# A change to a kernel

A Trainium2 kernel in raw Bass. Each change is traced through the code before it is run; then its result is given, and at the end why.

## The inputs

The reference program's inputs, by name, type and shape:

~~~text
x: float32 [2, 1024, 256]
ctx_1024: float32 [2, 77, 256]
mask_BxS2_bk0: bool [2, 77]
g_xattn: float32 [1]
g_ffn: float32 [1]
L0_xattn_W: float32 [256, 256]
L0_xattn_b: float32 [256]
L0_ffn_w_router: float32 [256, 8]
L0_ffn_fc1_w: float32 [8, 256, 512]
L0_ffn_fc2_w: float32 [8, 256, 256]
L0_ffn_gate_w: float32 [256, 512]
L0_ffn_up_w: float32 [256, 512]
L0_ffn_down_w: float32 [512, 256]
~~~

## The kernel

This version passes the check below. Parts that the changes do not touch are left out, as marked.

~~~python
import concourse.bass as bass
from concourse import mybir
from contextlib import ExitStack
F32 = mybir.dt.float32
F32R = mybir.dt.float32r
BF16 = mybir.dt.bfloat16
I32 = mybir.dt.int32
U8 = mybir.dt.uint8
ALU = mybir.AluOpType
ACT = mybir.ActivationFunctionType
X = mybir.AxisListType.X
P = 128
B, S, D = 2, 1024, 256
J = 77
E, I = 8, 256
F = 512
TOK = B * S
NT = TOK // P
TB = S // P
NG = 8
GT = NT // NG
GN = GT * P
K = D // P
FC = F // P
NS = 4
SN = TOK // NS
ST = SN // P
UNITS = NS * FC
REGION = TOK + P
PAD_ROW = E * REGION
ROW = D + 4
N_TILES = (2 * TOK + E * (P - 1)) // P
# ... lines 33 to 35 left out
SCH = 6
WCH = 3 * E
CHUNKS = SCH + WCH
SLOTS = 4
LOADS = 8
SMALL = 2 + K + K * E
# ... lines 42 to 52 stand in the diff
    parts = nc.dram_tensor("parts", [2 * TOK, D], F32).ap()
    x_v = x.rearrange("b (p t) d -> b p t d", t=TB)
    out_v = out.rearrange("b (p t) d -> b p t d", t=TB)
    parts_v = parts.rearrange("(k b p t) d -> k b p t d", k=2, b=B, t=TB)
    with ExitStack() as ctx:
# ... lines 58 to 60 left out
        def sb(name, shape, dt=F32):
            n = 1
            for d in shape[1:]:
                n *= d
            n *= 2 if dt is BF16 else 1 if dt is U8 else 4
            h = at_byte(name, shape, dt, here[0])
            here[0] += (n + 31) // 32 * 32
            return h
# ... lines 69 to 77 left out
        acc = sb("acc", [P, NT, D])
        hrows_at = here[0]
        hrows = sb("hrows", [P, NT, ROW])
# ... lines 81 to 85 left out
        act_hi = sb("act_hi", [P, 2, 512], F32R)
        act_lo = sb("act_lo", [P, 2, 512], F32R)
# ... lines 88 to 111 left out
        m_xt_hi = at_byte("m_xt_hi", [P, 2, D], F32R, ht_hi_at)
        m_xt_lo = at_byte("m_xt_lo", [P, 2, D], F32R, ht_hi_at + 2048)
# ... lines 114 to 116 left out
        ident = sb("ident", [P, P])
        ones = sb("ones", [P, P], BF16)
        before = sb("before", [P, P], BF16)
# ... lines 120 to 147 left out
        slotf = sb("slotf", [P, 2, HT])
        slot = sb("slot", [P, NH, 2, HT], I32)
        e_m8 = sb("e_m8", [P, E])
        e_reg = sb("e_reg", [P, E])
        tix = sb("tix", [P, N_TILES])
# ... lines 153 to 155 left out
        cnti = sb("cnti", [P, 3, E], I32)
        cum = sb("cum", [P, 5, E])
        turns_f = sb("turns_f", [P, 2, SLOTS])
        turns_i = sb("turns_i", [P, 2, SLOTS], I32)
# ... lines 160 to 167 stand in the diff
        dst = sb("dst", [P, N_TILES], I32)
        w_t = sb("w_t", [P, N_TILES])
        pad_rows = sb("pad_rows", [P, ROW])
# ... lines 171 to 183 stand in the diff
        x_in = [sem(f"x_in{g}") for g in range(NG)]
        small_in, wt_in, yT_in, y_in, mask_in = (sem(n) for n in ("small_in", "wt_in", "yT_in", "y_in", "mask_in"))
        chunk_in = [sem(f"chunk_in{i}") for i in range(CHUNKS // 2)]
        tile_in = [sem(f"tile_in{i}") for i in range(LOADS)]
        part_out = [sem(f"part_out{i}") for i in range(SLOTS)]
        low_in = [sem(f"low_in{g}") for g in range(NS)]
        high_in = [sem(f"high_in{g}") for g in range(NS)]
        def after(eng, name, value):
            if not (isinstance(value, int) and value <= 0):
                eng.wait_ge(s[name], value)
# ... lines 194 to 199 left out
        def batch_of(g):
            return g // (NG // B)
        def chunk_bufs(i):
            c = ORDER[i]
            raw_, hi_, lo_ = (sw_raw, sw_hi, sw_lo) if c < SCH else (ew_raw, ew_hi, ew_lo)
# ... lines 205 to 215 stand in the diff
        block = ctx.enter_context(nc.Block())
        @block.sync
        def _(sp):
            def load_x(g):
                b, t = g // (NG // B), GT * (g % (NG // B))
                sp.dma_start(acc[:, GT * g:GT * g + GT, :], x_v[b, :, t:t + GT, :]).then_inc(x_in[g], 16)
            load_x(0)
            sp.dma_start(sm[:], small).then_inc(small_in, 16)
            sp.dma_start(mrow[:], mask).then_inc(mask_in, 16)
            load_x(1)
            sp.wait_ge(x_in[0], 16)
            for g in range(2, NG):
                load_x(g)
            for i in range(0, CHUNKS, 2):
                c = ORDER[i]
                to = sw_raw[:, c:c + 2, :] if c < SCH else ew_raw[:, c - SCH:c - SCH + 2, :]
                sp.dma_start(to, chunks[c:c + 2].rearrange("c p n -> p c n")).then_inc(chunk_in[i // 2], 16)
            after(sp, "const_r", 6)
            sp.dma_start(rows[PAD_ROW:PAD_ROW + P, :], pad_rows[:]).then_inc(s["pads"], 16)
            after(sp, "tb", 2)
            for e in range(E):
                c = sp.value_load(cnti[0:1, 0, e:e + 1], min_val=0, max_val=TOK)
# ... lines 238 to 244 stand in the diff
                off = sp.value_load(t_off[0:1, t:t + 1], min_val=0, max_val=PAD_ROW)
                sp.dma_start(hrows[:, t % LOADS, :], rows[bass.ds(off, P), :]).then_inc(tile_in[t % LOADS], 16)
            for part, landed, buf in ((0, low_in, low_buf), (1, high_in, high_buf)):
                least = (TOK if part == 0 else 2 * TOK) // P // SLOTS
                n = [sp.value_load(turns_n[0:1, part, p:p + 1], min_val=16 * least, max_val=16 * N_TILES)
                     for p in range(SLOTS)]
                for p in range(SLOTS):
                    sp.wait_ge(part_out[p], n[p])
                for g in range(NS):
                    b, t = g // (NS // B), ST * (g % (NS // B))
                    sp.dma_start(buf[:, ST * g:ST * g + ST, :], parts_v[part, b, :, t:t + ST, :])\
# ... lines 256 to 261 stand in the diff
        @block.gpsimd
        def _(pool):
            pool.memset(ident[:], 0.0).then_inc(s["const_i"], 1)
            pool.memset(half[:], -0.5).then_inc(s["const_m"], 1)
            pool.wait_ge(s["const_i"], 1)
            pool.affine_select(out=ident[:], in_=ident[:], compare_op=ALU.not_equal, fill=1.0, base=0,
# ... lines 268 to 270 left out
            def rstd(which, sl, ve, mv, nm, rs):
                n = sl.stop - sl.start
                pool.tensor_scalar(ve[:, sl], mv[:, sl, 1], EPS, None, ALU.add).then_inc(s["pre" + which], 1)
                pool.tensor_scalar(nm[:, sl], mv[:, sl, 0], -1.0, None, ALU.mult).then_inc(s["pre" + which], 1)
# ... lines 275 to 280 left out
            def norm_first(g):
                after(pool, "rstd1", g + 1)
                after(pool, "xt_ps", g - 1)
                for j in range(GT):
                    i = GT * g + j
                    pool.tensor_scalar(xn[g % 2][:, j, :], acc[:, i, :], nm1[:, i:i + 1], rs1[:, i:i + 1],
                                       ALU.add, ALU.mult).then_inc(s["xn_ready"], 1)
            def rstd_second(g):
# ... lines 289 to 292 left out
                pool.tensor_tensor(out=nb2[:, sl], in0=nm2[:, sl], in1=rs2[:, sl], op=ALU.mult).then_inc(s["rstd2"], 1)
# ... lines 294 to 308 left out
            pool.memset(pad_rows[:, 0:D], 0.0).then_inc(s["const_r"], 1)
            pool.memset(pad_rows[:, D:D + 1], NOWHERE).then_inc(s["const_r"], 1)
            pool.memset(pad_rows[:, D + 1:ROW], 0.0).then_inc(s["const_r"], 3)
            def weigh(h):
                sl = slice(HT * h, HT * h + HT)
                after(pool, "picked", h + 1)
                pool.tensor_tensor(out=low_first[:, sl], in0=idx[:, 0, sl], in1=idx[:, 1, sl], op=ALU.subtract)\
                    .then_inc(s["wts"], 1)
                pool.tensor_tensor(out=wsm[:, 1, sl], in0=mx[:, 0, sl], in1=mx[:, 1, sl], op=ALU.subtract)\
                    .then_inc(s["wts"], 1)
                pool.wait_ge(s["wts"], 6 * h + 2)
                pool.tensor_scalar(i_low[:, sl], low_first[:, sl], 0.0, float(E), ALU.min, ALU.add).then_inc(s["wts"], 1)
                pool.tensor_scalar(wsm[:, 0, sl], low_first[:, sl], 0.0, 2.0, ALU.is_lt, ALU.mult).then_inc(s["wts"], 1)
                pool.wait_ge(s["wts"], 6 * h + 4)
                pool.tensor_tensor(out=hrows[:, sl, D + 1], in0=i_low[:, sl], in1=idx[:, 1, sl], op=ALU.add)\
                    .then_inc(s["fields"], 1)
                pool.tensor_scalar(wsm[:, 0, sl], wsm[:, 0, sl], -1.0, None, ALU.add).then_inc(s["wts"], 1)
                pool.wait_ge(s["wts"], 6 * h + 5)
                pool.tensor_tensor(out=wsm[:, 2, sl], in0=wsm[:, 0, sl], in1=wsm[:, 1, sl], op=ALU.mult)\
                    .then_inc(s["wts"], 1)
            def weight_fields(h):
                sl = slice(HT * h, HT * h + HT)
                after(pool, "tg_half", 2)
                after(pool, "w_tanh", h + 1)
                pool.tensor_scalar(hrows[:, sl, D + 2], wsm[:, 3, sl], tgh[:, 0:1], tgh[:, 0:1], ALU.mult, ALU.add)\
                    .then_inc(s["fields"], 1)
                pool.tensor_scalar(hrows[:, sl, D + 3], wsm[:, 3, sl], tgh[:, 1:2], None, ALU.mult)\
                    .then_inc(s["fields"], 1)
            def scatter(h, n0, n1):
                after(pool, "h_ready", HT * (h + 1))
                after(pool, "fields", 3 * (h + 1))
                after(pool, "const_r", 6)
                after(pool, "slots", h + 1)
                for n in range(n0, n1):
                    k, i = n % 2, n // 2
                    pool.indirect_dma_start(
                        out=rows, out_offset=bass.IndirectOffsetOnAxis(ap=slot[:, h, k, i:i + 1], axis=0),
                        in_=hrows[:, HT * h + i, :], in_offset=None, bounds_check=PAD_ROW - 1, oob_is_err=False,
# ... lines 347 to 352 stand in the diff
                    norm_first(t + 1)
                if 0 <= t - 2 < NG:
                    rstd_second(t - 2)
# ... lines 356 to 370 stand in the diff
                pool.indirect_dma_start(
                    out=parts, out_offset=bass.IndirectOffsetOnAxis(ap=dst[:, t:t + 1], axis=0),
                    in_=y_out[:, t % SLOTS, :], in_offset=None, bounds_check=2 * TOK - 1, oob_is_err=False,
                ).then_inc(part_out[t % SLOTS], 16)
        @block.scalar
        def _(a):
            a.dma_start(wt[:], W_t).then_inc(wt_in, 16)
            a.dma_start(yT[:], ctx_t).then_inc(yT_in, 16)
            a.dma_start(y_sb_[:], ctx_in).then_inc(y_in, 16)
            def hi(out_, in_, name):
# ... lines 381 to 390 stand in the diff
            hi(wr[:, :, 0:E], wr_raw, "wr_h")
            def context_relu():
                after(a, "yp_ps", 1)
                for o in range(K):
                    a.activation(yp[:, o, :], bank[7][:, o * B * J:(o + 1) * B * J], ACT.Relu, bias=bcol[:, o:o + 1])\
                        .then_inc(s["yp_r"], 1)
            def copy_xt(g):
                after(a, "xt_ps", g + 1)
                after(a, "xp_ps", K * (g - 1))
                hi(xt[g % 2][:], bank[0][:], "xt")
# ... lines 401 to 425 left out
            def silu(n):
                after(a, "gate_ps", n + 1)
                after(a, "act_l", n - 1)
                a.activation(act[:, n % 2, :], GU[n % 2][0][:], ACT.Silu).then_inc(s["sil"], 1)
            def silu_hi(n):
                after(a, "prod", n + 1)
                after(a, "dn_ps", n - 1)
                hi(act_hi[:, n % 2, :], act[:, n % 2, :], "act_h")
            def weight_tanh(h):
                sl = slice(HT * h, HT * h + HT)
                after(a, "wts", 6 * (h + 1))
                a.activation(wsm[:, 3, sl], wsm[:, 2, sl], ACT.Tanh, scale=0.5).then_inc(s["w_tanh"], 1)
            done = 0
            for t in range(NG):
# ... lines 440 to 451 left out
                for i in range(done, done + chunks_at(t)):
                    cut_hi(i)
                done += chunks_at(t)
# ... lines 455 to 457 left out
            silu(0)
            copy_eT(NG - 1)
            norm_second(NG - 2)
            turn_h(NG - 2)
# ... lines 462 to 474 stand in the diff
                    weight_tanh(1)
                for i in range(i, min(i + 3, CHUNKS)):
                    cut_hi(i)
                i = min(i + 1, CHUNKS)
                silu_hi(n)
# ... lines 480 to 486 stand in the diff
                a.activation(act[:, p, 0:I], M_H[p][:, 0:I], ACT.Silu).then_inc(s["m_sil"], 1)
# ... lines 488 to 494 stand in the diff
                if t >= SLOTS:
                    a.wait_ge(part_out[t % SLOTS], 16 * (t // SLOTS))
                a.activation(y_out[:, t % SLOTS, :], M_Y[p][:, 0:D], ACT.Identity, scale=w_t[:, t:t + 1])\
# ... lines 498 to 513 stand in the diff
                if t + 2 < N_TILES:
                    m_x(t + 2, t % 2)
                m_y(t - 2, t % 2)
# ... lines 517 to 539 stand in the diff
        def _(v):
            TT, TS, STT = v.tensor_tensor, v.tensor_scalar, v.scalar_tensor_tensor
            def lo(out_, in_, hi_, name):
                return TT(out_, in_, hi_.bitcast(F32), ALU.subtract).then_inc(s[name], 1)
            def stats_first(g):
                v.wait_ge(x_in[g], 16)
                for j in range(GT):
                    v.bn_stats(st1[:, GT * g + j, :], acc[:, GT * g + j, :]).then_inc(s["stats1"], 1)
                v.wait_ge(s["stats1"], GT * g + GT)
                for j in range(GT):
                    ins = v.bn_aggr(mv1[:, GT * g + j, :], st1[:, GT * g + j, :])
                ins.then_inc(s["mean1"], 1)
            def softmax_in(g):
                after(v, "sc_ps", g + 1)
                after(v, "eT_ps", g - 1)
                TT(s_in[g % 2][:], bank[2][:, 0:GT * J].rearrange("p (t j) -> p t j", t=GT),
                   bc_mid(mbias[:, batch_of(g), :], GT), ALU.add).then_inc(s["sc_in"], 1)
# ... lines 557 to 559 left out
            def softmax_out(g):
# ... lines 561 to 564 left out
                TS(s_coef[:, sl], s_inv[:, sl], tg[:, 0:1], None, ALU.mult).then_inc(s["coef"], 1)
            def residual(g):
                after(v, "mt_ps", g + 1)
                after(v, "coef", g + 1)
                for j in range(GT):
                    i = GT * g + j
                    STT(out=acc[:, i, :], in0=bank[4][:, j * D:j * D + D], scalar=s_coef[:, i:i + 1], in1=acc[:, i, :],
                        op0=ALU.mult, op1=ALU.add).then_inc(s["resid"], 1)
            def stats_second(g):
                for j in range(GT):
                    after(v, "resid", GT * g + j + 1)
                    v.bn_stats(st2[:, GT * g + j, :], acc[:, GT * g + j, :]).then_inc(s["stats2"], 1)
                after(v, "stats2", GT * g + GT)
                for j in range(GT):
                    ins = v.bn_aggr(mv2[:, GT * g + j, :], st2[:, GT * g + j, :])
                ins.then_inc(s["mean2"], 1)
# ... lines 581 to 584 left out
            def product(n):
                after(v, "sil", n + 1)
                after(v, "up_ps", n + 1)
                TT(act[:, n % 2, :], act[:, n % 2, :], GU[n % 2][1][:], ALU.mult).then_inc(s["prod"], 1)
            def product_lo(n):
                after(v, "act_h", n + 1)
                after(v, "dn_ps", n - 1)
                lo(act_lo[:, n % 2, :], act[:, n % 2, :], act_hi[:, n % 2, :], "act_l")
            def add_down(g):
                after(v, "dn_ps", FC * g + FC if g < NS - 1 else 0)
                for j in range(ST):
                    i = ST * g + j
                    if g == NS - 1:
                        after(v, "last_ps", j // 2 + 1)
                    STT(out=acc[:, i, :], in0=BD[g][j // 2][:, (j % 2) * D:(j % 2) * D + D], scalar=tg[:, 1:2],
                        in1=acc[:, i, :], op0=ALU.mult, op1=ALU.add).then_inc(s["dn_added"], 1)
# ... lines 601 to 603 left out
            TS(mbias[:], mrow[:], -BIG, None, ALU.mult).then_inc(s["mask_b"], 1)
# ... lines 605 to 607 left out
            TS(tgh[:, 0:1], tg[:, 1:2], 0.5, None, ALU.mult).then_inc(s["tg_half"], 1)
            TS(tgh[:, 1:2], tg[:, 1:2], -1.0 / TOK, None, ALU.mult).then_inc(s["tg_half"], 1)
            n = {"rt": 0, "tb": 0}
            def then(ins, name="rt"):
                ins.then_inc(s[name], 1)
                n[name] += 1
                v.wait_ge(s[name], n[name])
# ... lines 615 to 618 left out
            def top(h, k):
                sl = slice(HT * h, HT * h + HT)
                then(v.tensor_reduce(mx[:, k, sl], lg[:], X, ALU.max))
                then(TT(qa[:], lg[:], bc_last(mx[:, k, sl], E), ALU.is_equal))
                then(TT(qa[:], qa[:], bc_mid(e_m8[:], HT), ALU.mult))
                then(v.tensor_reduce(idx[:, k, sl], qa[:], X, ALU.min))
                then(TT(oh[:, k], bc_mid(e_m8[:], HT), bc_last(idx[:, k, sl], E), ALU.is_equal))
            def first_choice(h):
                after(v, "lg_read", h + 1)
                then(TT(lg[:], lgx[:, :, 0:E], lgx[:, :, E:2 * E], ALU.add))
                top(h, 0)
            def second_choice(h):
                sl = slice(HT * h, HT * h + HT)
                then(STT(out=lg[:], in0=oh[:, 0], scalar=-BIG, in1=lg[:], op0=ALU.mult, op1=ALU.add))
                top(h, 1)
                TT(pick[:, sl, :], oh[:, 0], oh[:, 1], ALU.add).then_inc(s["picked"], 1)
            def slots(h, ps):
                after(v, "rank_ps", h + 1)
                rk = ps[:, 0:HT * E].rearrange("p (t e) -> p t e", e=E)
                TT(place[:], rk, bc_mid(e_reg[:], HT), ALU.add).then_inc(s["placed"], 1)
                after(v, "placed", h + 1)
                then(TT(q[:].rearrange("p k t e -> p k (t e)"), oh[:].rearrange("p k t e -> p k (t e)"),
                        bc_mid(place[:].rearrange("p t e -> p (t e)"), 2), ALU.mult))
# ... lines 642 to 651 stand in the diff
                    stats_second(t - 2)
                if 0 <= t - 1:
                    if t == 1:
# ... lines 655 to 657 left out
                    stats_first(2 * t + 2)
                    stats_first(2 * t + 3)
                if 0 <= t - 1:
# ... lines 661 to 666 stand in the diff
            stats_second(NG - 2)
            softmax_in(NG - 1)
            turn_h(NG - 3)
            first_choice(0)
            second_choice(0)
# ... lines 672 to 681 stand in the diff
            product(2)
            product_lo(2)
            read_logits(1)
            first_choice(1)
            product(3)
            second_choice(1)
            product_lo(3)
            cut_later(3)
            product(4)
# ... lines 691 to 699 stand in the diff
            v.wait_ge(s["tb"], 1)
            then(v.tensor_copy(cnti[:, 0, :], cnt[:]), "tb")
            then(TS(cnti[:, 1, :], cnt[:], float(P - 1), None, ALU.add), "tb")
            then(TS(cnti[:, 2, :], cnti[:, 1, :], 7, None, ALU.arith_shift_right), "tb")
            then(v.tensor_copy(cum[:, 0, :], cnti[:, 2, :]), "tb")
            product(6)
            for i, d in enumerate((1, 2, 4)):
                v.tensor_copy(cum[:, i + 1, 0:d], cum[:, i, 0:d]).then_inc(s["tb"], 1)
                n["tb"] += 1
                then(TT(cum[:, i + 1, d:E], cum[:, i, d:E], cum[:, i, 0:E - d], ALU.add), "tb")
            for k in range(2):
                TS(turns_f[:, k, :], down3[:], cum[:, 3, E - 2 + k:E - 1 + k], None, ALU.add).then_inc(s["tb"], 1)
            n["tb"] += 2
            product_lo(6)
            cut_later(6)
            v.wait_ge(s["tb"], n["tb"])
            then(v.tensor_copy(turns_i[:], turns_f[:]), "tb")
            TS(turns_n[:], turns_i[:], 2, 4, ALU.arith_shift_right, ALU.logical_shift_left).then_inc(s["tiles_known"], 1)
# ... lines 718 to 725 stand in the diff
            v.memset(cmp9b[:, :, E], float(PAD_ROW)).then_inc(s["tb"], 1)
            n["tb"] += 1
            then(STT(out=cmp9b[:, :, 0:E], in0=bc_last(tix[:], E), scalar=float(P), in1=bc_mid(cum[:, 2, :], N_TILES),
                     op0=ALU.mult, op1=ALU.add), "tb")
            product_lo(7)
            cut_later(7)
            then(TT(cmp9[:], bc_mid(e9[:], N_TILES), bc_last(t_exp[:], E + 1), ALU.is_equal), "tb")
            then(TT(cmp9b[:], cmp9b[:], cmp9[:], ALU.mult), "tb")
            then(v.tensor_reduce(t_offf[:], cmp9b[:], X, ALU.add), "tb")
            v.tensor_copy(t_off[:], t_offf[:]).then_inc(s["tiles_known"], 1)
            for u in range(8, U0 - 1):
                product(u)
                if u % FC == 1:
                    add_down(u // FC - 1)
                cut_later(u)
# ... lines 741 to 747 stand in the diff
                TS(dst_tmp[:, t:t + 1], hrows[:, i, D + 1:D + 2], t_exp[:, t:t + 1], float(TOK),
                   ALU.not_equal, ALU.mult).then_inc(s["dst_t"], 1)
                after(v, "dst_t", t + 1)
                TT(dst[:, t:t + 1], dst_tmp[:, t:t + 1], hrows[:, i, D:D + 1], ALU.add).then_inc(s["dst_f"], 1)
                STT(out=w_t[:, t:t + 1], in0=dst_tmp[:, t:t + 1], scalar=hrows[:, i, D + 3:D + 4],
                    in1=hrows[:, i, D + 2:D + 3], op0=ALU.mult, op1=ALU.add).then_inc(s["w_f"], 1)
            def m_prod(t, p):
                after(v, "m_sil", t + 1)
# ... lines 756 to 773 stand in the diff
            for t in range(2, N_TILES):
                m_prod(t, t % 2)
                m_a(t - 1, 1 - t % 2)
                if t + 2 < N_TILES:
                    m_x(t + 2, t % 2)
                    m_dst(t + 2)
            m_a(N_TILES - 1, (N_TILES - 1) % 2)
            def add_low(g):
                sl = slice(ST * g, ST * g + ST)
                v.wait_ge(low_in[g], 16)
                after(v, "dn_added", ST * min(g + 1, NS - 1))
                TT(acc[:, sl, :], acc[:, sl, :], low_buf[:, sl, :], ALU.add).then_inc(s["low_added"], 1)
            def add_high(g):
                sl = slice(ST * g, ST * g + ST)
                v.wait_ge(high_in[g], 16)
                after(v, "low_added", g + 1)
                TT(acc[:, sl, :], acc[:, sl, :], high_buf[:, sl, :], ALU.add).then_inc(s["done"], 1)
# ... lines 791 to 809 stand in the diff
        def _(pe):
            both = lambda h, l, *ix: (h[ix], l[ix])
            full_ = slice(None)
            def mm3(ps, lhs, rhs, n, first=True, last=True, lone=True):
                i, total, ins = 0, 3 * n, None
                for k in range(n):
                    (lh, ll), (rh, rl) = lhs(k), rhs(k)
                    for a, b in ((lh, rh), (lh, rl), (ll, rh)):
                        ins = pe.matmul(ps, a, b, start=first and i == 0, stop=last and i == total - 1,
                                        skip_group_check=not lone)
                        i += 1
                return ins
            after(pe, "const_i", 2)
            for _ in range(14):
                pe.matmul(bank[2][:, 0:P], ident[:], ident[:], start=True, stop=True)
            pe.wait_ge(wt_in, 16)
            pe.wait_ge(yT_in, 16)
            for o in range(K):
                for k in range(K):
                    ins = pe.matmul(bank[7][:, o * B * J:(o + 1) * B * J], wt[:, k, o * P:o * P + P], yT[:, k, :],
                                    start=k == 0, stop=k == K - 1)
            ins.then_inc(s["yp_ps"], 1)
            def turn_x(g):
                after(pe, "xn_ready", GT * (g + 1))
                after(pe, "xt", g)
                for k in range(K):
                    for j in range(GT):
                        ins = pe.transpose(bank[0][:, k * GN + j * P:k * GN + j * P + P],
                                           xn[g % 2][:, j, k * P:(k + 1) * P], ident[:])
                ins.then_inc(s["xt_ps"], 1)
            def project(g):
                after(pe, "xt", g + 1)
                after(pe, "xp", K * g)
                for o in range(K):
                    for k in range(K):
                        ins = pe.matmul(BP[o][:, 0:GN], wt[:, k, o * P:o * P + P], xt[g % 2][:, k, :],
                                        start=k == 0, stop=k == K - 1)
                    ins.then_inc(s["xp_ps"], 1)
            def scores(g):
# ... lines 849 to 851 left out
                for j in range(GT):
                    for k in range(K):
                        ins = pe.matmul(bank[2][:, j * J:(j + 1) * J], xp[g % 2][:, k, j * P:j * P + P],
                                        yp[:, k, b * J:(b + 1) * J], start=k == 0, stop=k == K - 1)
                ins.then_inc(s["sc_ps"], 1)
            def turn_e(g):
                after(pe, "sc_exp", GT * (g + 1))
                after(pe, "eT", g)
                for j in range(GT):
                    ins = pe.transpose(bank[3][0:J, j * P:(j + 1) * P], s_in[g % 2][:, j, :], ident[:])
                ins.then_inc(s["eT_ps"], 1)
            def matched(g):
# ... lines 864 to 866 left out
                for j in range(GT):
                    ins = pe.matmul(bank[4][:, j * D:j * D + D], eT[g % 2][:, j * P:j * P + P], y_sb_[:, b, :],
                                    start=True, stop=True)
                ins.then_inc(s["mt_ps"], 1)
            def turn_h(g):
                after(pe, "h_ready", GT * (g + 1))
                after(pe, "ht_l", g)
                for k in range(K):
                    for j in range(GT):
                        ins = pe.transpose(bank[5][:, k * GN + j * P:k * GN + j * P + P],
                                           hrows[:, GT * g + j, k * P:(k + 1) * P], ident[:])
                ins.then_inc(s["hT_ps"], 1)
            def router(g):
                after(pe, "ht_l", g + 1)
                for j in range(GT):
                    i = GT * g + j
                    at_ = i * 2 * E
                    for k in range(K):
                        pe.matmul(bank[6][:, at_:at_ + 2 * E], ht_hi[:, k, i * P:(i + 1) * P], wr[:, k, :],
                                  start=k == 0, stop=False, skip_group_check=True)
                        ins = pe.matmul(bank[6][:, at_:at_ + E], ht_lo[:, k, i * P:(i + 1) * P], wr[:, k, 0:E],
                                        start=False, stop=k == K - 1, skip_group_check=True)
                ins.then_inc(s["lg_ps"], 1)
            def rank(h, ps):
                after(pe, "picked", h + 1)
                last = h == NH - 1
                here_ = HT * h
                pe.matmul(ps[:, 0:HT * E], before[:], pick[:, here_:here_ + HT, :].rearrange("p t e -> p (t e)"),
                          start=True, stop=False, skip_group_check=True)
                for j in range(here_ + HT if last else HT - 1):
                    t0 = max(0, j + 1 - here_)
                    t1 = HT + 1 if last else HT
                    ins = pe.matmul(ps[:, t0 * E:t1 * E].rearrange("p (t e) -> p t e", e=E), ones[:],
                                    bc_mid(pick[:, j, :], t1 - t0), start=False, stop=t1 == t0 + 1,
                                    skip_group_check=True)
                ins.then_inc(s["rank_ps"], 1)
            def gate_up(n):
                g, f = n // FC, n % FC
                after(pe, "ht_l", (SN // GN) * (g + 1))
                after(pe, "chunk_lp", 4)
                after(pe, "prod", n - 1)
                for ps, c, name in ((GU[n % 2][0], 0, "gate_ps"), (GU[n % 2][1], 2, "up_ps")):
                    mm3(ps[:], lambda k: both(sw_hi, sw_lo, full_, c + k, slice(f * P, f * P + P)),
                        lambda k: both(ht_hi, ht_lo, full_, k, slice(g * SN, (g + 1) * SN)), K).then_inc(s[name], 1)
            def down(n):
# ... lines 912 to 923 stand in the diff
                              lambda k: both(sw_hi, sw_lo, full_, 4 + f // 2, slice((f % 2) * D, (f % 2) * D + D)),
                              1, first=f == 0 and j % 2 == 0, last=f == FC - 1, lone=False)
                    if n == UNITS - 1 and j % 2 == 1:
                        ins.then_inc(s["last_ps"], 1)
                if n < UNITS - 1:
                    ins.then_inc(s["dn_ps"], 1)
# ... lines 930 to 951 left out
            gate_up(0)
            after(pe, "lg_read", 1)
            router(NG - 4)
            turn_e(NG - 1)
            router(NG - 3)
# ... lines 957 to 965 stand in the diff
            after(pe, "resid", NT)
            after(pe, "placed", 1)
            down(0)
            router(NG - 1)
            for n in range(3, U0 - 1):
                gate_up(n)
                down(n - 2)
                if n == 5:
                    rank(1, bank[5])
# ... lines 975 to 983 stand in the diff
                                      max_val=E - 1, skip_runtime_bounds_check_because="t_w is held to 0..E-1")
            def weights(e, c, lo_, hi_):
                return tuple(at(w, 3 * e + c)[:, lo_:hi_] for w in (ew_hi, ew_lo))
# ... lines 987 to 1004 stand in the diff
                after(pe, "y_sb", t - 1)
                mm3(M_Y[p][:, 0:D], lambda k: both(act_hi, act_lo, full_, p, slice(k * P, k * P + P)),
                    lambda k: weights(e, 2, k * D, k * D + D), K).then_inc(s["y2_ps"], 1)
# ... lines 1008 to 1037 stand in the diff
                    m_up(t + 1, 1 - p, e[t + 1])
            m_turn_a(N_TILES - 1, (N_TILES - 1) % 2)
            for t in (N_TILES - 2, N_TILES - 1):
                m_down(t, t % 2, e[t])
            after(pe, "m_prod", N_TILES)
            gate_up(U0)
# ... lines 1044 to 1054 stand in the diff
    from concourse import mybir as _mybir
    from concourse.bass_utils import run_bass_kernel_spmd as _run
    get = lambda name: _np.ascontiguousarray(inputs[name])
# ... lines 1058 to 1064 left out
    down = lambda a: a.reshape(-1, 2, P, D).transpose(0, 2, 1, 3).reshape(-1, P, 512)
    fc1, fc2 = get("L0_ffn_fc1_w"), get("L0_ffn_fc2_w")
    ew = _np.concatenate([fc1.reshape(E, K, P, 512), down(fc2).reshape(E, 1, P, 512)], axis=1).reshape(WCH, P, 512)
    arrays = {
        "x": get("x"),
        "ctx_t": by_part(ctx.transpose(2, 0, 1).reshape(D, B * J)),
        "ctx": ctx.transpose(1, 0, 2),
        "mask": _np.broadcast_to(get("mask_BxS2_bk0")[None], (P, B, J)),
# ... lines 1073 to 1083 left out
~~~

## The check

Each version is built for the chip and then run in the instruction-level simulator with its race detector on. The run must end, and the outputs must be finite and agree with the reference within bounds. A version can fail by a data race, a semaphore race, a deadlock, NaN or inf, wrong values, a read of memory that it has not written, or a refusal by the build. The simulator fills memory that was never written with NaN and refuses most reads of bytes that still belong to an earlier tile. The race detector takes semaphore waits and drains, with what follows from them, as order. Queue order serves between TensorE's matmuls and transposes, except in the row-tile case below; on another engine it does not order a compute instruction's write after an earlier compute instruction's read, whatever the distance. It also counts as data races, when nothing orders them, two engines on one PSUM bank and 32-partition quadrant, reads included; two matmuls from different row tiles of one tiling mode into one bank and quadrant; and two Pool instructions in which different Q7 cores both read or both write the same 16 partitions, the cores being counted from each operand's start partition. A wait on an engine's compute instruction covers its earlier compute instructions. Most reads of SBUF or PSUM bytes last written under another tensor's name are refused, padding included.

## Change 1, to the kernel above

~~~diff
--- before.py
+++ after.py
@@ -42,11 +42,11 @@
 NH = 2
 HT = NT // NH
 IN_A = 8
-HELD = FC
+HELD = 2
 U0 = UNITS - HELD
-LATE_E = 3
-LATE = range(SCH + 3 * (E - LATE_E) - 4, CHUNKS - 4)
-LATER = {3: 1, 4: 1, 5: 2, 6: 1, 7: 1, 8: 2, 9: 2, 10: 3}
+BY_DVE = range(IN_A, IN_A + 5)
+MID = range(IN_A + 5, IN_A + 7)
+LATER = {3: 1, 4: 1, 5: 1, 6: 1, 7: 1, 8: 2, 9: 2, 10: 3, 11: 2, 12: 1}
 ORDER = list(range(SCH + 8)) + list(range(SCH + 12, CHUNKS)) + list(range(SCH + 8, SCH + 12))
 def build(nc, x, ctx_t, ctx_in, mask, small, W_t, chunks, out):
     rows = nc.dram_tensor("rows", [PAD_ROW + P, ROW], F32).ap()
@@ -160,8 +160,6 @@
         turns_n = sb("turns_n", [P, 2, SLOTS], I32)
         t_exp = sb("t_exp", [P, N_TILES])
         t_w = sb("t_w", [P, N_TILES], I32)
-        t_needf = sb("t_needf", [P, N_TILES])
-        t_need = sb("t_need", [P, N_TILES], I32)
         t_off = sb("t_off", [P, N_TILES], I32)
         t_offf = sb("t_offf", [P, N_TILES])
         dst_tmp = sb("dst_tmp", [P, N_TILES])
@@ -171,13 +169,13 @@
         assert here[0] <= 229376, here[0]
         bank = [ctx.enter_context(nc.psum_tensor(f"bank{i}", [P, 512], F32)) for i in range(8)]
         GU = ((bank[0], bank[1]), (bank[2], bank[3]))
-        BD = ((bank[4], bank[7]), (bank[5], bank[6]), (bank[4], bank[7]), (bank[4], bank[7]))
+        BD = ((bank[4], bank[7]), (bank[4], bank[7]), (bank[5], bank[6]), (bank[4], bank[7]))
         BP = (bank[1], bank[7])
-        M_H, M_Y, M_A, M_X = (bank[0], bank[1]), (bank[4], bank[7]), (bank[2], bank[3]), (bank[5], bank[6])
+        M_H, M_Y, M_A, M_X = (bank[0], bank[1]), (bank[5], bank[6]), bank[3], bank[2]
         names = """const_i const_c const_r const_m stats1 mean1 pre1 rstd1 xn_ready yp_ps yp_r tanh_g tg_half mask_b wr_h wr_l
             xt_ps xt xp_ps xp sc_ps sc_in sc_max sc_exp eT_ps eT mt_ps s_inv coef resid stats2 mean2 pre2 pow2 rstd2 h_ready
             hT_ps ht_h ht_l lg_ps lg_read rt picked rank_ps placed wts w_sign w_tanh fields slots scattered pads tb tiles_known
-            chunk_h chunk_lp chunk_lv gate_ps up_ps sil prod act_h act_l dn_ps dn_added
+            chunk_h chunk_lp chunk_lv gate_ps up_ps chunk_hv sil prod act_h act_l dn_ps dn_added
             xT_ps xT_h xT_l h1_ps m_sil m_prod aT_ps aT_h aT_l y2_ps y_sb dst_t dst_f w_f
             low_added done last_ps outs""".split()
         s = {n: sem(n) for n in names}
@@ -205,11 +203,12 @@
             c = c if c < SCH else c - SCH
             return raw_[:, c, :], hi_[:, c, :], lo_[:, c, :]
         def by_pool(i):
-            return i < IN_A or i in LATE
+            return i < IN_A or i in MID
         def chunks_at(slot_):
             return 1 if 1 <= slot_ <= IN_A else 0
         def cut_lo(eng, i):
-            after(eng, "chunk_h", i + 1)
+            if i not in BY_DVE:
+                after(eng, "chunk_h", i + 1 if i < IN_A else i + 1 - len(BY_DVE))
             raw_, hi_, lo_ = chunk_bufs(i)
             eng.tensor_tensor(out=lo_, in0=raw_, in1=hi_.bitcast(F32), op=ALU.subtract)\
                 .then_inc(s["chunk_lp" if by_pool(i) else "chunk_lv"], 1)
@@ -238,7 +237,7 @@
                 sp.dma_start(rows[bass.ds(c + e * REGION, P), :], pad_rows[:]).then_inc(s["pads"], 16)
             after(sp, "pads", 16 * (E + 1))
             after(sp, "scattered", 16 * 2 * NT)
-            after(sp, "tiles_known", 4)
+            after(sp, "tiles_known", 3)
             for t in range(N_TILES):
                 after(sp, "xT_ps", t - LOADS + 1)
                 after(sp, "w_f", t - LOADS + 1)
@@ -256,6 +255,10 @@
                         .then_inc(landed[g], 16)
             for p in range(SLOTS):
                 sp.wait_ge(part_out[p], 16 * ((N_TILES + SLOTS - 1 - p) // SLOTS))
+            for g in range(NS - 1):
+                after(sp, "done", g + 1)
+                b, t = g // (NS // B), ST * (g % (NS // B))
+                sp.dma_start(out_v[b, :, t:t + ST, :], acc[:, ST * g:ST * g + ST, :]).then_inc(s["outs"], 16)
             after(sp, "dn_added", TOK // P)
             sp.dma_start(out_v[B - 1, :, TB - 2:TB, :], acc[:, NT - 2:NT, :]).then_inc(s["outs"], 16)
             after(sp, "outs", 16 * (NS + 1))
@@ -347,6 +350,8 @@
                     ).then_inc(s["scattered"], 16)
             done = 0
             for t in range(NG + 2):
+                if t == NG + 1:
+                    weigh(0)
                 if t in (1, 2, 3):
                     rstd_first(2 * t, 2 * t + 2)
                 if 2 <= t + 1 < NG:
@@ -356,15 +361,16 @@
                 for i in range(done, done + chunks_at(t)):
                     cut_lo(pool, i)
                 done += chunks_at(t)
-            weigh(0)
             weight_fields(0)
-            scatter(0, 0, HT)
+            scatter(0, 0, 6)
+            cut_lo(pool, MID[0])
+            scatter(0, 6, HT)
             weigh(1)
-            scatter(0, HT, 2 * HT)
+            scatter(0, HT, HT + 6)
+            cut_lo(pool, MID[1])
+            scatter(0, HT + 6, 2 * HT)
             weight_fields(1)
             scatter(1, 0, 2 * HT)
-            for i in LATE:
-                cut_lo(pool, i)
             for t in range(N_TILES):
                 after(pool, "dst_f", t + 1)
                 after(pool, "y_sb", t + 1)
@@ -381,10 +387,10 @@
                 return a.activation(out_, in_, ACT.Identity).then_inc(s[name], 1)
             def cut_hi(i):
                 a.wait_ge(chunk_in[i // 2], 16)
-                if i == IN_A:
+                if i == MID[0]:
                     after(a, "mt_ps", NG)
                 if i == CHUNKS - 4:
-                    after(a, "tiles_known", 4)
+                    after(a, "tiles_known", 3)
                 hi(chunk_bufs(i)[1], chunk_bufs(i)[0], "chunk_h")
             a.wait_ge(small_in, 16)
             a.activation(tg[:], sm[:, 0:2], ACT.Tanh).then_inc(s["tanh_g"], 1)
@@ -462,13 +468,13 @@
             silu(1)
             silu_hi(0)
             cut_hi(IN_A - 1)
+            weight_tanh(0)
             norm_second(NG - 1)
-            weight_tanh(0)
             silu(2)
             silu_hi(1)
             turn_h(NG - 1)
             silu_hi(2)
-            i = IN_A
+            i = MID[0]
             for n in range(3, U0 - 1):
                 silu(n)
                 if n == 5:
@@ -480,7 +486,7 @@
             def m_x(t, p):
                 after(a, "xT_ps", t + 1)
                 after(a, "h1_ps", t - 1)
-                hi(m_xt_hi[:, p, :], M_X[p][:, 0:D], "xT_h")
+                hi(m_xt_hi[:, p, :], M_X[:, 0:D], "xT_h")
             def m_silu(t, p):
                 after(a, "h1_ps", t + 1)
                 after(a, "aT_ps", t - 1)
@@ -488,7 +494,7 @@
             def m_a(t, p):
                 after(a, "aT_ps", t + 1)
                 after(a, "y2_ps", t - 1)
-                hi(act_hi[:, p, 0:I], M_A[p][:, 0:I], "aT_h")
+                hi(act_hi[:, p, 0:I], M_A[:, 0:I], "aT_h")
             def m_y(t, p):
                 after(a, "y2_ps", t + 1)
                 after(a, "w_f", t + 1)
@@ -498,16 +504,17 @@
                     .then_inc(s["y_sb"], 1)
             silu(U0 - 1)
             m_x(0, 0)
-            m_x(1, 1)
             silu_hi(U0 - 1)
             after(a, "act_l", U0 - 1)
             m_silu(0, 0)
+            m_x(1, 1)
             after(a, "act_l", U0)
             m_silu(1, 1)
             m_x(2, 0)
-            after(a, "dn_ps", U0)
+            after(a, "dn_ps", U0 - 1)
             m_a(0, 0)
             m_x(3, 1)
+            after(a, "dn_ps", U0)
             for t in range(2, N_TILES):
                 m_silu(t, t % 2)
                 m_a(t - 1, 1 - t % 2)
@@ -517,23 +524,11 @@
             m_a(N_TILES - 1, (N_TILES - 1) % 2)
             for t in (N_TILES - 2, N_TILES - 1):
                 m_y(t, t % 2)
-            def send(g):
-                after(a, "done", g + 1)
-                b, t = g // (NS // B), ST * (g % (NS // B))
-                a.dma_start(out_v[b, :, t:t + ST, :], acc[:, ST * g:ST * g + ST, :]).then_inc(s["outs"], 16)
             after(a, "aT_ps", N_TILES)
             after(a, "y2_ps", N_TILES)
-            silu(U0)
-            silu_hi(U0)
-            silu(U0 + 1)
-            silu_hi(U0 + 1)
-            silu(U0 + 2)
-            send(0)
-            silu_hi(U0 + 2)
-            silu(U0 + 3)
-            send(1)
-            silu_hi(U0 + 3)
-            send(2)
+            for n in range(U0, UNITS):
+                silu(n)
+                silu_hi(n)
             after(a, "dn_added", TOK // P - 2)
             a.dma_start(out_v[B - 1, :, TB - ST:TB - 2, :], acc[:, NT - ST:NT - 2, :]).then_inc(s["outs"], 16)
         @block.vector
@@ -642,10 +637,16 @@
                 then(v.tensor_reduce(slotf[:], q[:], X, ALU.add))
                 v.tensor_copy(slot[:, h], slotf[:]).then_inc(s["slots"], 1)
             def cut_later(u):
-                mine = [i for i in range(CHUNKS) if not by_pool(i)]
+                mine = range(MID.stop, CHUNKS)
                 first = sum(m for w, m in LATER.items() if w < u)
                 for i in mine[first:first + LATER.get(u, 0)]:
                     cut_lo(v, i)
+            def cut_both(i):
+                v.wait_ge(chunk_in[i // 2], 16)
+                raw_, hi_, _ = chunk_bufs(i)
+                v.tensor_copy(hi_, raw_).then_inc(s["chunk_hv"], 1)
+                after(v, "chunk_hv", BY_DVE.index(i) + 1)
+                cut_lo(v, i)
             for t in range(NG):
                 if 0 <= t - 2:
                     residual(t - 2)
@@ -661,6 +662,7 @@
                     softmax_out(t - 1)
                 if 0 <= t - 3:
                     turn_h(t - 3)
+                    cut_both(BY_DVE[t - 3])
             after(v, "const_c", 7)
             read_logits(0)
             residual(NG - 2)
@@ -672,10 +674,10 @@
             softmax_out(NG - 1)
             residual(NG - 1)
             stats_second(NG - 1)
+            slots(0, bank[7])
             turn_h(NG - 2)
             product(0)
             product_lo(0)
-            slots(0, bank[7])
             product(1)
             product_lo(1)
             turn_h(NG - 1)
@@ -691,9 +693,9 @@
             cut_later(4)
             product_lo(4)
             product(5)
+            add_down(0)
             slots(1, bank[5])
             v.tensor_copy(cnt[:], bank[5][:, HT * E:(HT + 1) * E]).then_inc(s["tb"], 1)
-            add_down(0)
             cut_later(5)
             product_lo(5)
             n["tb"] = 1
@@ -718,8 +720,6 @@
             then(TT(cmp9[:, :, 0:E], bc_mid(cum[:, 3, :], N_TILES), bc_last(tix[:], E), ALU.is_le), "tb")
             then(v.tensor_reduce(t_exp[:], cmp9[:, :, 0:E], X, ALU.add), "tb")
             TS(t_w[:], t_exp[:], float(E - 1), None, ALU.min).then_inc(s["tiles_known"], 1)
-            then(TS(t_needf[:], t_exp[:], 3.0, IN_A - 3.0 * (E - 1 - LATE_E), ALU.mult, ALU.add), "tb")
-            TS(t_need[:], t_needf[:], float(IN_A), float(IN_A + len(LATE)), ALU.max, ALU.min).then_inc(s["tiles_known"], 1)
             then(TT(cum[:, 4, :], cum[:, 3, :], cum[:, 0, :], ALU.subtract), "tb")
             product(7)
             then(STT(out=cum[:, 2, :], in0=cum[:, 4, :], scalar=-float(P), in1=e_reg[:], op0=ALU.mult, op1=ALU.add), "tb")
@@ -741,7 +741,7 @@
                 product_lo(u)
             def m_x(t, p):
                 after(v, "xT_h", t + 1)
-                lo(m_xt_lo[:, p, :], M_X[p][:, 0:D], m_xt_hi[:, p, :], "xT_l")
+                lo(m_xt_lo[:, p, :], M_X[:, 0:D], m_xt_hi[:, p, :], "xT_l")
             def m_dst(t):
                 i = t % LOADS
                 v.wait_ge(tile_in[i], 16 * (t // LOADS + 1))
@@ -756,18 +756,18 @@
                 TT(act[:, p, 0:I], act[:, p, 0:I], M_H[p][:, I:2 * I], ALU.mult).then_inc(s["m_prod"], 1)
             def m_a(t, p):
                 after(v, "aT_h", t + 1)
-                lo(act_lo[:, p, 0:I], M_A[p][:, 0:I], act_hi[:, p, 0:I], "aT_l")
+                lo(act_lo[:, p, 0:I], M_A[:, 0:I], act_hi[:, p, 0:I], "aT_l")
             product(U0 - 1)
             m_x(0, 0)
+            m_dst(0)
+            product_lo(U0 - 1)
+            add_down(NS - 2)
             m_x(1, 1)
-            product_lo(U0 - 1)
-            m_dst(0)
             m_prod(0, 0)
             m_dst(1)
             m_prod(1, 1)
             m_x(2, 0)
             m_a(0, 0)
-            add_down(NS - 2)
             m_x(3, 1)
             m_dst(2)
             m_dst(3)
@@ -791,19 +791,14 @@
             add_low(0)
             add_low(1)
             product(U0)
+            add_low(2)
             product_lo(U0)
-            add_low(2)
+            add_low(3)
             product(U0 + 1)
+            add_high(0)
             product_lo(U0 + 1)
-            add_low(3)
-            add_high(0)
-            add_high(1)
-            product(U0 + 2)
-            product_lo(U0 + 2)
-            add_high(2)
-            product(U0 + 3)
-            product_lo(U0 + 3)
-            add_high(3)
+            for g in range(1, NS):
+                add_high(g)
             after(v, "done", NS)
             add_down(NS - 1)
         @block.tensor
@@ -912,12 +907,10 @@
                 g, f = n // FC, n % FC
                 after(pe, "chunk_lp", SCH)
                 after(pe, "act_l", n + 1)
-                if f == 0 and g == 1:
+                if f == 0 and g == 2:
                     after(pe, "tb", 1)
-                elif f == 0 and g == 2:
-                    after(pe, "dn_added", ST)
-                elif f == 0 and g == 3:
-                    after(pe, "y_sb", N_TILES)
+                elif f == 0:
+                    after(pe, "dn_added", ST * min(g, 2))
                 for j in range(ST):
                     ins = mm3(BD[g][j // 2][:, (j % 2) * D:(j % 2) * D + D],
                               lambda k: both(act_hi, act_lo, full_, n % 2, slice(j * P, j * P + P)),
@@ -957,9 +950,9 @@
             matched(NG - 1)
             turn_h(NG - 2)
             after(pe, "eT", NG)
-            gate_up(1)
             after(pe, "const_c", 2)
             rank(0, bank[7])
+            gate_up(1)
             router(NG - 2)
             gate_up(2)
             turn_h(NG - 1)
@@ -975,9 +968,9 @@
             def m_turn_x(t, p):
                 i = t % LOADS
                 pe.wait_ge(tile_in[i], 16 * (t // LOADS + 1))
-                after(pe, "xT_l", t - 1)
+                after(pe, "xT_l", t)
                 for k in range(K):
-                    ins = pe.transpose(M_X[p][:, k * P:(k + 1) * P], hrows[:, i, k * P:(k + 1) * P], ident[:])
+                    ins = pe.transpose(M_X[:, k * P:(k + 1) * P], hrows[:, i, k * P:(k + 1) * P], ident[:])
                 ins.then_inc(s["xT_ps"], 1)
             def expert_of(t):
                 return nc.values_load(t_w[0:1, bass.ds(t, 1)], engines=(mybir.EngineType.PE,), min_val=0,
@@ -987,18 +980,13 @@
             def m_up(t, p, e):
                 after(pe, "xT_l", t + 1)
                 after(pe, "m_prod", t - 1)
-                if t < 4:
-                    need = pe.value_load(t_need[0:1, t:t + 1], min_val=IN_A, max_val=IN_A + len(LATE))
-                    after(pe, "chunk_lp", need)
-                elif t == 4:
-                    after(pe, "chunk_lp", IN_A + len(LATE))
                 mm3(M_H[p][:], lambda k: both(m_xt_hi, m_xt_lo, full_, p, slice(k * P, k * P + P)),
                     lambda k: weights(e, k, 0, 512), K).then_inc(s["h1_ps"], 1)
             def m_turn_a(t, p):
                 after(pe, "m_prod", t + 1)
-                after(pe, "aT_l", t - 1)
+                after(pe, "aT_l", t)
                 for k in range(K):
-                    ins = pe.transpose(M_A[p][:, k * P:(k + 1) * P], act[:, p, k * P:(k + 1) * P], ident[:])
+                    ins = pe.transpose(M_A[:, k * P:(k + 1) * P], act[:, p, k * P:(k + 1) * P], ident[:])
                 ins.then_inc(s["aT_ps"], 1)
             def m_down(t, p, e):
                 after(pe, "aT_l", t + 1)
@@ -1008,30 +996,31 @@
             after(pe, "slots", NH)
             after(pe, "tb", 1)
             gate_up(U0 - 1)
-            after(pe, "dn_added", ST * 2)
+            after(pe, "sil", U0)
             m_turn_x(0, 0)
-            m_turn_x(1, 1)
             down(U0 - 3)
-            after(pe, "chunk_lv", CHUNKS - IN_A - len(LATE))
-            after(pe, "prod", U0 - 1)
-            after(pe, "tiles_known", 4)
+            after(pe, "chunk_lp", IN_A + len(MID))
+            after(pe, "chunk_lv", CHUNKS - IN_A - len(MID))
+            after(pe, "prod", U0)
+            after(pe, "tiles_known", 3)
             e = [expert_of(0)]
             m_up(0, 0, e[0])
+            m_turn_x(1, 1)
             down(U0 - 2)
             e.append(expert_of(1))
             m_up(1, 1, e[1])
-            down(U0 - 1)
             m_turn_x(2, 0)
             m_turn_a(0, 0)
+            down(U0 - 1)
             m_turn_x(3, 1)
             e.append(expert_of(2))
             m_up(2, 0, e[2])
             after(pe, "dn_added", ST * 3)
             for t in range(2, N_TILES):
                 p = t % 2
-                m_turn_a(t - 1, 1 - p)
                 if t + 2 < N_TILES:
                     m_turn_x(t + 2, p)
+                m_turn_a(t - 1, 1 - p)
                 m_down(t - 2, p, e[t - 2])
                 if t + 1 < N_TILES:
                     e.append(expert_of(t + 1))
@@ -1044,11 +1033,7 @@
             after(pe, "aT_l", N_TILES)
             gate_up(U0 + 1)
             down(U0)
-            gate_up(U0 + 2)
-            gate_up(U0 + 3)
             down(U0 + 1)
-            down(U0 + 2)
-            down(U0 + 3)
 def kernel(**inputs):
     import numpy as _np
     import concourse.bacc as _bacc
~~~

### Trace

1. The diff in order.
- Constants: `HELD = 2`, so U0 = 14; new `BY_DVE` (8..12), `MID` (13, 14) and `LATER`; the LATE names go.
- SBUF: `t_needf` and `t_need` go.
- Banks: `BD` entries 1 and 2 change; `M_Y` is (5, 6); `M_A` is bank 3 and `M_X` is bank 2, both now single. New semaphore `chunk_hv`.
- `by_pool`, `cut_lo`: new chunk split and new `chunk_h` counts.
- SP: `tiles_known` 3; three output sends move here.
- Pool: `weigh(0)` moves to t = 9; the MID cuts sit between the scatters.
- ACT: `cut_hi` starts at `MID[0]`, its waits change; `weight_tanh(0)` and the m_x order move; the sends leave.
- DVE: `cut_both`; `slots(0)`, `add_down` and the expert prologue move; the tail is shorter.
- PE: `down` waits, `rank(0)`, m_turn_x and m_turn_a waits, prologue, tail.

2. Chunk counts. CHUNKS = 6 + 24 = 30. Pool cuts 0..7 plus 13 and 14: `chunk_lp` ends at 10, and PE waits `IN_A + len(MID)` = 10. DVE cuts 5 by `cut_both` and `mine` = 15..29, 15 chunks. `LATER` sums to 1+1+1+1+1+2+2+3+2+1 = 15, over u = 3..12, and the last loop runs u = 8..12. `chunk_lv` reaches 20 = 30 − 10. ACT does 0..7 and then 13 onward, so chunk 13 is the ninth `chunk_h`; `i + 1 - len(BY_DVE)` = 9. These agree.

3. `cut_both(BY_DVE[t - 3])` runs at t = 3..7 for chunks 8..12, waits on `chunk_in[i // 2]`, writes hi, then waits for `chunk_hv` 1..5 before the subtraction. Is `hi_` possibly over bytes still in use? Previously ACT waited `mt_ps` NG at chunk 8; now it waits at 13. The overlay addresses are in lines left out, so the printed code does not settle which chunk first needs that wait. Left open.

4. `tiles_known`. Increments left: `turns_n`, `t_w`, `t_off`, in all 3. The increment with `t_need` is gone, and SP, PE and ACT all wait for 3. The total matches. When does the third come, and can ACT wait for it where it now does?

5. The ACT loop by hand: `i = MID[0]` = 13, then for n from 3: `silu(n)`, up to three `cut_hi`, `i = min(i + 1, CHUNKS)`, `silu_hi(n)`.
- n = 3: chunks 13, 14, 15, then i = 16.
- n = 4: 16, 17, 18.
- n = 5: 19, 20, 21.
- n = 6: 22, 23, 24.
- n = 7: 25, 26, 27.
- n = 8: 28, 29; after that nothing.
`if i == CHUNKS - 4: after(a, "tiles_known", 3)` fires at i = 26, in trip n = 7, before `silu_hi(7)`. With the old start of 8 the trips were 8–10, 11–13, 14–16, 17–19, 20–22, 23–25 and 26 at n = 9. The wait has moved two trips earlier.

6. DVE side of that wait. The third increment is `v.tensor_copy(t_off[:], t_offf[:])`. Printed order before it: `product(7)`, the STT into `cum[:, 2, :]`, the `cmp9b` work, `product_lo(7)`, `cut_later(7)`, the two `cmp9` products and the reduce. `product_lo(7)` opens with `after(v, "act_h", n + 1)`, which is `act_h` >= 8. Could another instruction provide the eighth count? `act_h` is incremented by `silu_hi`, once per call, in order 0, 1, 2, then 3..7; the eighth is `silu_hi(7)`. The other printed writer of `act_hi`, ACT's `m_a`, counts `aT_h`.

So ACT at `cut_hi(26)` needs `t_off`; DVE before `t_off` needs `silu_hi(7)`; `silu_hi(7)` follows `cut_hi(26)` in the ACT stream. An engine's wait blocks its later instructions; the Trainium skill says each engine has its own instruction stream and that the ScalarE queue is strict FIFO. The circle closes on every schedule. With the old start, `silu_hi(7)` and `silu_hi(8)` came before the wait at n = 9, and the DVE could pass.

7. Does the run get that far, and is an ordering fault met sooner? Scatter: `cut_lo(pool, 13)` needs `chunk_h` 9 and chunk 14 needs 10, both from trip n = 3. `weigh(1)` needs `picked` 2, which DVE gives after `product(3)`. `weigh(0)` at t = 9 needs `picked` 1, which comes before `stats_second(NG - 1)`; no circle there. ACT's earlier `weight_tanh(0)` needs `wts` 6 from `weigh(0)`, before `rstd_second(7)`: closes. `rank(0, bank[7])` before `gate_up(1)` and `slots(0)` before `turn_h(NG - 2)`: rank needs `picked` 1 and the transpose of h 6, not DVE's copy of it, so it closes. `cut_later(7)` takes chunk 19, whose `chunk_h` is 15, from n = 5.

8. Banks. BD group 1 reuses 4 and 7 behind `dn_added` 4. Group 2 on 5 and 6 starts at `down(8)` behind `tb` 1, after `slots(1)` has read bank 5 and DVE has passed `read_logits(1)`. Group 3 on 4 and 7 waits `dn_added` 8. `M_Y` on 5 and 6 is behind `dn_added` 12. `M_X` on bank 2 waits `sil` 14, whose last reader was `silu(13)`, and each later turn waits `xT_l` t. `M_A` on bank 3 waits `m_prod`, after `product(13)` on DVE, and `aT_l` t. No conflict in the printed lines.

9. Tail. `m_a(0, 0)` writes `act_hi` half 0 after `dn_ps` 13, so `down(12)` is past; half 1 follows `dn_ps` 14. `gate_up(14)` uses banks 0 and 1, `gate_up(15)` banks 2 and 3. SP sends three groups on `done`, ACT and SP send one piece each: 5 = NS + 1. These close, though the run would not reach them.

10. Weighing. The certain fault is the three-step circle among `cut_hi(26)`, `product_lo(7)` and `silu_hi(7)`, met on every schedule. The `mt_ps` placement in step 3 is only possible, and lies on unseen addresses. The forecast is a deadlock in which ACT waits on `tiles_known` 3 with the value short of it, and DVE waits on `act_h` 8.

Verdict before the run: it deadlocks (chance of passing: 3 in 100).

### Result

The version deadlocked.

~~~text
DeadlockException: Deadlock detected!
simulate(): machine quiescent with 31 timeline(s) still parked — deadlock:
  core 0 I-1310: parked on SemWait { wait: SyncWait { sync_type: semaphore, id: 178, ant_name: Some("dst_f"), wait_mode: sem_ge_imm, wait_value: Some(1), wait_reg: None }, receive_overhead_ns: 8 }
  core 0 I-1751: parked on SemWait { wait: SyncWait { sync_type: semaphore, id: 153, ant_name: Some("tiles_known"), wait_mode: sem_ge_imm, wait_value: Some(3), wait_reg: None }, receive_overhead_ns: 8 }
  core 0 I-2733: parked on SemWait { wait: SyncWait { sync_type: semaphore, id: 162, ant_name: Some("act_h"), wait_mode: sem_ge_imm, wait_value: Some(8), wait_reg: None }, receive_overhead_ns: 11 }
  core 0 I-303: parked on SemWait { wait: SyncWait { sync_type: semaphore, id: 153, ant_name: Some("tiles_known"), wait_mode: sem_ge_imm, wait_value: Some(3), wait_reg: None }, receive_overhead_ns: 0 }
  core 0 I-3914: parked on SemWait { wait: SyncWait { sync_type: semaphore, id: 163, ant_name: Some("act_l"), wait_mode: sem_ge_imm, wait_value: Some(8), wait_reg: None }, receive_overhead_ns: 29 }
[cut]
~~~

## Trying a fix

Steps 5 and 6 found it. `act_h` 8 is the DVE in `product_lo(7)`; the `tiles_known` 3 waits are ACT and SP; PE's `act_l` 8 and Pool's `dst_f` 1 follow. ACT must reach chunk 26 after `silu_hi(7)`: two cuts per trip suffice.

~~~diff
--- before.py
+++ after.py
@@ -480,5 +480,5 @@
                 if n == 5:
                     weight_tanh(1)
-                for i in range(i, min(i + 3, CHUNKS)):
+                for i in range(i, min(i + 2, CHUNKS)):
                     cut_hi(i)
                 i = min(i + 1, CHUNKS)
~~~

Chunk 26 falls in trip n = 9, after `silu_hi(7)`, so `t_off` can be written. All 17 chunks end by n = 11, and every chunk that `cut_later(u)` takes is cut by trip u, before `silu_hi(u + 1)`, so no new circle appears. The remaining risk is a race hidden by the deadlock. Chance of passing: 66 in 100.

The patched version passed the check.

The run confirms that the circle is gone and shows no race at the left-out overlay addresses; the patched version was not run on a chip. The patch cures the fault and gives up one cut per trip. The forecast's "is cut by trip u" is false for u = 3: `cut_later(3)` takes chunk 15, cut in trip 4. That is still before `silu_hi(4)`, so no circle follows.

## Why change 1 failed

A wait must not stand ahead of an instruction, in its own engine's stream, on which its producer depends. This follows from the code's waits and from the in-order queues that the trace takes from the Trainium skill, so a chip would hang too (not run). Before the change, the start at `IN_A` kept the wait for the routing values behind `silu_hi(7)`, which the DVE's stream needs before it writes the last of them.

The trace in hindsight. The forecast before the run was right, and steps 5 and 6 decided it. Their counts and step 4's hold on a recount: trips of three from 13, chunk 26 at n = 9 from the old start, and three increments of `tiles_known`.

Step 3 rested on left-out overlay addresses. The patched version keeps `cut_both` and the wait at `MID[0]`, so the doubt closes for the simulator only; for a chip it stays open (not run). The arrangements of banks and tail in steps 8 and 9 likewise stand in a version that passes.

To carry over. When a loop's starting index or its step per trip changes, recompute the trip in which an index-triggered wait fires, and check that its producer does not need an instruction the waiting engine issues later in that trip or after.
